# Transformer layer: modulated attention, then a routed top-two expert feed-forward block

A Trainium2 kernel in raw Bass, and a series of changes to it. Each change is traced through the code, then its result is given.

The kernel runs one transformer layer over four chunks of 512 tokens: a modulated layer norm, sixteen attention heads taken in pairs, an output projection, a second norm and a feed-forward block with two chosen experts per token. Each engine has its own instruction stream, and counting semaphores are all that orders one against another. The `aux` tensor is a ring of three PSUM banks: the tensor engine posts `fill` when fill number k is in bank `k % RING`, and the vector engine posts `freed` when it has consumed that fill. In the prologue, normalised tiles are transposed, modulated into `hT`, split into high parts (scalar engine) and low parts (vector engine), and projected for the first head. Storage is reused: `a_high` lies on the bytes of `x`, `a_low` on those of `hT`, and `xn` is a view of `sum_dve`.

## The inputs

The reference program's inputs, by name, type and shape:

~~~text
L0_attn_X: float32 [1, 2048, 128]
L0_attn_W_qkv: float32 [128, 3072]
L0_attn_W_out: float32 [1024, 128]
L0_ffn_Wg: float32 [128, 8]
L0_ffn_W1: float32 [8, 128, 256]
L0_ffn_W2: float32 [8, 128, 256]
L0_ffn_W3: float32 [8, 256, 128]
L0_c: float32 [1, 128]
L0_wmod: float32 [128, 768]
~~~

## The kernel

This version passes the check below. Parts that the changes do not touch are left out, as marked.

~~~python
from contextlib import ExitStack
import concourse.bass as bass
from concourse import mybir
F32 = mybir.dt.float32
F32R = mybir.dt.float32r
ALU = mybir.AluOpType
ACT = mybir.ActivationFunctionType
AX_X = mybir.AxisListType.X
P = 128
BANK = 512
HEADS = 16
DH = 64
EPS = 1e-5
NEVER = -3.0e38
TOP = 0.25
DVE_KTS = (11, 15)
POOL_ADDS = {kt: max(n, 1) for n, kt in enumerate(kt for kt in range(16) if kt not in DVE_KTS)}
POOL_PER_HALF = max(POOL_ADDS.values())
PT_RING = 4
RING = 3
NCHUNK = 4
KT = 16
STEPS = 2 * KT
DEN_AT = 3
OUT_AT = 11
PROJ_AT = (0, 2, 5, 7)
LAST_OUT_AT = 8
BACK_AT, NORM_AT, TURNED_AT, LOGITS_AT = 25, 28, 29, 30
SPLIT_HEAD_AT = 22
SPLIT_AT = 12
TURN_AT = 30
MAX_FILLS = 4 * KT
MAX_BLOCKS = (0,) * 9 + (3, 4, 2, 3, 4, 4, 4) + (2, 2, 4, 3, 3, 3, 3, 3, 3, 3, 3, 3, 3, 2, 0, 0)
assert sum(MAX_BLOCKS) == MAX_FILLS and len(MAX_BLOCKS) == STEPS
def aux_work(t, prepare, prior, prior_odd):
    kt = t % KT
    work = []
    if prepare and t in PROJ_AT:
        work.append(("project", PROJ_AT.index(t)))
    if kt == DEN_AT and prior:
        work.append(("sums", 0))
# ... lines 42 to 49 left out
def layer(nc, X, W_qkv, W_out, Wg, W1, W2, W3, C, Wmod, out):
    tokens, D = X.shape[1], X.shape[2]
    E, _, HID = W1.shape
    TT = tokens // P
    HH = HID // P
    PAIRS = HEADS // 2
    assert D == P and tokens == NCHUNK * BANK and HEADS * DH == W_out.shape[0] and HH == 2 and TT == KT
    FILLS_MOD, FILLS_LN = 1, TT // 4
    FILLS_PREP = NCHUNK + MAX_FILLS + 1
    def head_work(i, par, t):
        begins = isinstance(i, int) and i == 0
        ends = isinstance(i, int) and i == PAIRS - 1
        half = 2 * par + t // KT
        work = aux_work(t, not (ends and par == 1), not (begins and half == 0), half in (0, 3) and not (ends and half == 3))
        if ends and par == 1:
            work += {KT + LAST_OUT_AT: [("output", 0), ("output", 1)], BACK_AT: [("back", 0), ("back", 1)],
                     TURNED_AT: [("turned", 0), ("turned", 1)], LOGITS_AT: [("logits", 0)]}.get(t, [])
        return work
    FILLS_FIRST = sum(len(head_work(0, par, t)) for par in range(2) for t in range(STEPS))
    FILLS_TURN = sum(len(head_work(1, par, t)) for par in range(2) for t in range(STEPS))
    PROLOGUE = FILLS_MOD + FILLS_LN + FILLS_PREP
    TURNED = [FILLS_MOD + max(2 * c - 1, 0) for c in range(NCHUNK)]
    PROJECTED = [FILLS_MOD + min(2 * c + 2, 2 * NCHUNK - 1) for c in range(NCHUNK)]
    assert sorted(TURNED + PROJECTED) == list(range(FILLS_MOD, FILLS_MOD + 2 * NCHUNK))
    def turn_fills(i):
        if isinstance(i, int) and i == 0:
            return PROLOGUE
        return PROLOGUE + FILLS_FIRST - FILLS_TURN + FILLS_TURN * i
    LAST = turn_fills(PAIRS - 1) + sum(len(head_work(PAIRS - 1, par, t)) for par in range(2) for t in range(STEPS))
    HALF_TILES = TT // 2
    ctx = ExitStack()
    with ctx:
        def sb(name, shape, dt=F32):
            return ctx.enter_context(nc.sbuf_tensor(name, shape, dt))
        def sem(name):
            return ctx.enter_context(nc.semaphore(name))
        with nc.sbuf_tensor("a_high", [P, tokens], F32R) as a_high:
            pass
        x = sb("x", [P, TT, D])
        with nc.sbuf_tensor("a_low", [P, tokens], F32R) as a_low:
            pass
        hT = sb("hT", [P, tokens])
        khl = [sb(f"khl{n}", [P, tokens], F32R) for n in range(2)]
        kh1 = [sb(f"kh1{n}", [DH + 1, tokens], F32R) for n in range(2)]
# ... lines 94 to 97 left out
        w_qkv = probs[:, 0:3, :].rearrange("p a b -> p (a b)")
        w_v = w_qkv.rearrange("p (h j d) -> p j h d", j=3, d=DH)[:, 2, :, :]
        sum_pool = sb("sum_pool", [P, 2 * BANK])
        sum_dve = sb("sum_dve", [P, 2 * BANK])
        with nc.sbuf_tensor("w_v_parts", [P, 2, HEADS * DH], F32R) as w_v_parts:
            pass
        attn = sb("attn", [P, NCHUNK, BANK])
        y = sb("y", [P, tokens])
        rden = sb("rden", [P, BANK])
# ... lines 107 to 114 left out
        c_wide = sb("c_wide", [P, P])
        mods = sb("mods", [P, 8])
        modt = sb("modt", [P, 8])
        gb_row = sb("gb_row", [P, D])
        gb_tmp = sb("gb_tmp", [P, 2 * D])
        rank = sb("rank", [P, TT, E])
        stats = sb("stats", [P, TT, 6])
        mv = sb("mv", [P, TT, 2])
        rstd, var, std = sb("rstd", [P, TT]), sb("var", [P, TT]), sb("std", [P, TT])
        xn = sum_dve[:, :].rearrange("p (t n) -> p t n", n=D)
        max4 = sb("max4", [P, KT, NCHUNK])
        maxq = sb("maxq", [P, KT])
        neg_max = sb("neg_max", [KT, P], F32R)
        score = ctx.enter_context(nc.psum_tensor("score", [P, RING, BANK], F32))
        out_acc = ctx.enter_context(nc.psum_tensor("out_acc", [P, 2, BANK], F32))
        aux = ctx.enter_context(nc.psum_tensor("aux", [P, RING, BANK], F32))
        with nc.sbuf_tensor("v_all", [P, HEADS, KT * DH], F32) as v_all:
            pass
        with nc.sbuf_tensor("w1_w2", [P, 2, E, HID], F32) as w1_w2:
# ... lines 134 to 141 left out
        wg_sb = sb("wg", [P, E])[:, :]
        lg, lg2, key, hot1, hot2, comb = (sb(name, [P, TT, E]) for name in ("lg", "lg2", "key", "hot1", "hot2", "comb"))
        comb_j = sb("comb_j", [P, 4, E])[:, :, :]
        top1, top2, pick, dlt, wt1, wt2 = (sb(name, [P, TT]) for name in ("top1", "top2", "pick", "dlt", "wt1", "wt2"))
        xn2 = sb("xn2", [P, TT // 2, D])
        def ring_fill(k, moved):
            return aux[:, k % RING, :], k + moved - RING + 1 if k >= RING else moved, k + moved + 1
        def late_fill(k):
            return (aux, score)[k % 2][:, 2, :], LAST + max(k - 1, 0), LAST + k + 1
        modulation_in, x_in, w_qkv_in = sem("modulation_in"), sem("x_in"), sem("w_qkv_in")
        w_head_in = [sem("w_head_in0"), sem("w_head_in1")]
        v_in, wo_in, row_in, ffn_in = sem("v_in"), sem("wo_in"), sem("row_in"), sem("ffn_in")
# ... lines 154 to 162 left out
        v_ok = sem("v_ok")
        wv_high_ok = sem("wv_high_ok")
        wv_low_ok = sem("wv_low_ok")
        wh_high_ok = sem("wh_high_ok")
# ... lines 167 to 194 left out
        def pair_loop(eng, body):
            body(0)
            with eng.Fori(1, PAIRS - 1) as i:
                body(i)
            body(PAIRS - 1)
        def chunk_loop(eng, body):
            body(0)
            body(1)
            with eng.Fori(2, NCHUNK) as j:
                body(j)
        def is_number(j, block_number, n):
            return isinstance(j, int) and block_number == n
        def is_first(i):
            return isinstance(i, int) and i == 0
        def is_last(i):
            return isinstance(i, int) and i == PAIRS - 1
        @block.sync
        def _(sp):
            sp.dma_start(silu_c[:, 0:1], C.rearrange("a d -> d a")).then_inc(modulation_in, 16)
            sp.dma_start(wmod[:, :], Wmod).then_inc(modulation_in, 16)
            sp.dma_start(x[:, :, :], X[0].rearrange("(t p) c -> p t c", p=P)).then_inc(x_in, 16)
            sp.dma_start(w_qkv, W_qkv).then_inc(w_qkv_in, 16)
            for n in range(2):
                sp.dma_start(w_head[n][:, :], W_qkv[:, 3 * DH * n:3 * DH * n + 2 * DH]).then_inc(w_head_in[n], 16)
            def max_row(n):
                sp.dma_start(qlm[n][DH:DH + 1, :].bitcast(F32), neg_max[:, :].bitcast(F32)
                             ).then_inc(row_in, 16)
            sp.wait_ge(v_ok, 2 * TT)
            sp.dma_start(v_h[0][:, :, :].rearrange("p k d -> p (k d)"), v_all[:, 0, :]).then_inc(v_in, 16)
            sp.wait_ge(freed, PROLOGUE)
# ... lines 225 to 253 left out
            sp.dma_start(wg_sb, Wg).then_inc(ffn_in, 16)
            sp.wait_ge(wh_low_ok, HEADS)
            sp.dma_start(x[:, :, :], X[0].rearrange("(t p) c -> p t c", p=P)).then_inc(x_in, 16)
            sp.dma_start(w1_w2[:, 0, :, :], W1.rearrange("e c n -> c e n")).then_inc(ffn_in, 16)
# ... lines 258 to 260 left out
            def store(j):
                sp.wait_ge(moe_ok, E * j + E)
                sp.dma_start(out_chunks[bass.ds(j, 1), :, :, :].rearrange("j p t c -> (j p) t c"), moe
                             ).then_inc(stored, 16)
            chunk_loop(sp, store)
            sp.wait_ge(stored, 16 * NCHUNK)
        @block.gpsimd
        def _(pool):
# ... lines 269 to 287 left out
                            pool.wait_ge(sums_ok, 4 * i + half)
                        pool.tensor_tensor(sum_pool[:, :], probs[:, 0, :], probs[:, 1, :], ALU.add
                                           ).then_inc(pool_sum, 1)
            pair_loop(pool, body)
        @block.scalar
        def _(act):
            act.wait_ge(modulation_in, 32)
            act.activation(silu_c[:, 1:2], silu_c[:, 0:1], ACT.Exp, scale=-1.0).then_inc(exp_c, 1)
            act.wait_ge(var_ok, 1)
            act.sqrt(std[:, :], var[:, :]).then_inc(std_ok, 1)
            def high_parts(n, c, k, moved):
                cols = slice(c * BANK, (c + 1) * BANK)
                act.wait_ge(fill, k + moved + 1)
                act.copy(qhh[n][0:DH, cols], aux[0:DH, k % RING, :])
                act.copy(qhh[n][DH:P, cols], aux[0:DH, k % RING, :])
                act.copy(kh1[n][0:DH, cols], aux[DH:P, k % RING, :])
                act.copy(khl[n][0:DH, cols], aux[DH:P, k % RING, :]).then_inc(high_ok, 1)
            def head_weights_high(n):
                act.copy(w_head_high[:, :], w_head[n][:, :]).then_inc(wh_high_ok, 1)
            act.wait_ge(w_head_in[0], 16)
            head_weights_high(0)
            for c in range(NCHUNK + 1):
                if c < NCHUNK:
                    cols = slice(c * BANK, (c + 1) * BANK)
                    act.wait_ge(freed, TURNED[c] + 1)
                    act.copy(a_high[:, cols], hT[:, cols]).then_inc(h_high_ok, 1)
                if c > 0:
                    high_parts(0, c - 1, PROJECTED[c - 1], 0)
                if c == 1:
                    act.wait_ge(w_qkv_in, 16)
                    act.copy(w_v_parts[:, 0, :].rearrange("p (h d) -> p h d", d=DH), w_v).then_inc(wv_high_ok, 1)
            act.wait_ge(w_head_in[1], 16)
            head_weights_high(1)
            for n in range(2 * TT):
                t, g = divmod(n, 2)
                act.wait_ge(v_fill, n + 1)
                act.copy(v_all[:, 8 * g:8 * g + 8, DH * t:DH * (t + 1)],
                         score[:, n % RING, :].rearrange("p (h d) -> p h d", d=DH)).then_inc(v_ok, 1)
            def slot_free(i, half, kt):
                if is_first(i) and half == 0 and kt < PT_RING:
                    return
                act.wait_ge(pv_ok, 64 * i + 16 * half + kt - PT_RING + 1)
                old, before = (kt - PT_RING, 4 * i + half) if kt >= PT_RING else (kt - PT_RING + KT, 4 * i + half - 1)
                if old in POOL_ADDS:
                    act.wait_ge(pool_sum, POOL_PER_HALF * before + POOL_ADDS[old])
                else:
                    act.wait_ge(dve_sum, len(DVE_KTS) * before + DVE_KTS.index(old) + 1)
            def body(i):
                k, moved = 0, turn_fills(i)
                for par in range(2):
                    for t in range(STEPS):
                        for c in range(2):
# ... lines 340 to 345 left out
                        for what, n in head_work(i, par, t):
                            if what == "project":
                                high_parts(1 - par, n, k, moved)
                            k += 1
                        if not is_last(i) and t == SPLIT_HEAD_AT:
                            act.wait_ge(w_head_in[par], 16 * (i + 2))
                            head_weights_high(par)
                        if is_last(i) and par == 1:
                            if 0 <= t - SPLIT_AT < 2 * NCHUNK:
                                weights_high(t - SPLIT_AT)
                            if t == NORM_AT - 1:
# ... lines 357 to 362 left out
            def weights_high(n):
                cols = slice(BANK * (n % 4), BANK * (n % 4 + 1))
                act.wait_ge(ffn_in, 64)
                whole = w1_w2[:, n // 4, :, :].rearrange("p e n -> p (e n)")
                act.copy(w_highs[n // 4][:, cols], whole[:, cols]).then_inc(w_high_ok, 1)
            def tokens_high(c, done):
                cols = slice(BANK * c, BANK * (c + 1))
                act.wait_ge(freed, done)
                act.copy(h_high[:, cols], hT[:, cols]).then_inc(h_high_ok, 1)
            def root(f):
                tiles = slice(HALF_TILES * f, HALF_TILES * (f + 1))
                act.wait_ge(var_ok, 2 + f)
                act.sqrt(std[:, tiles], var[:, tiles]).then_inc(std_ok, 1)
            def exp_logits(f):
                tiles = slice(HALF_TILES * f, HALF_TILES * (f + 1))
                act.wait_ge(logits_ok, 1 + f)
                act.activation(wt2[:, tiles], dlt[:, tiles], ACT.Exp).then_inc(exp_ok, 1)
# ... lines 380 to 396 left out
        def _(dve):
            did = [0]
            def link(ins):
                did[0] += 1
                ins.then_inc(dve_did, 1)
                dve.wait_ge(dve_did, did[0])
            def normalise(t, to):
                dve.tensor_scalar(to, x[:, t, :], mv[:, t, 0:1], rstd[:, t:t + 1],
                                  ALU.subtract, ALU.mult).then_inc(tile_ok, 1)
            def variances(t0, t1):
                for t in range(t0, t1 - 1):
                    dve.bn_stats(stats[:, t, :], x[:, t, :])
                link(dve.bn_stats(stats[:, t1 - 1, :], x[:, t1 - 1, :]))
                for t in range(t0, t1 - 1):
                    dve.bn_aggr(mv[:, t, :], stats[:, t, :])
                link(dve.bn_aggr(mv[:, t1 - 1, :], stats[:, t1 - 1, :]))
                dve.tensor_scalar_add(var[:, t0:t1], mv[:, t0:t1, 1], EPS).then_inc(var_ok, 1)
            def inverse_roots(t0, t1, n):
                r, s, v = (a[:, t0:t1] for a in (rstd, std, var))
                dve.wait_ge(std_ok, n)
                link(dve.reciprocal(r, s))
                link(dve.tensor_tensor(s, r, r, ALU.mult))
                link(dve.tensor_tensor(s, s, v, ALU.mult))
                link(dve.tensor_scalar(s, s, -0.5, 1.5, ALU.mult, ALU.add))
                link(dve.tensor_tensor(r, r, s, ALU.mult))
            def modulate(c, place, shift, scale):
                bank, _, filled = place
                dve.wait_ge(fill, filled)
                dve.tensor_scalar(hT[:, c * BANK:(c + 1) * BANK], bank, mods[:, scale:scale + 1],
                                  mods[:, shift:shift + 1], ALU.mult, ALU.add).then_inc(freed, 1)
            def floor_gate(gate, tmp, size):
                link(dve.scalar_tensor_tensor(out=size, in0=gate, scalar=-1.0, in1=gate, op0=ALU.mult, op1=ALU.max))
                link(dve.tensor_scalar(tmp, gate, 0.0, 2.0, ALU.is_ge, ALU.mult))
                link(dve.tensor_scalar(size, size, TOP, None, ALU.max))
                link(dve.scalar_tensor_tensor(out=gate, in0=tmp, scalar=-1.0, in1=size, op0=ALU.add, op1=ALU.mult))
            for n in range(2):
                dve.memset(kh1[n][DH:DH + 1, :].bitcast(F32), 1.0)
            dve.wait_ge(exp_c, 1)
            link(dve.tensor_scalar_add(silu_c[:, 2:3], silu_c[:, 1:2], 1.0))
            link(dve.reciprocal(silu_c[:, 3:4], silu_c[:, 2:3]))
            link(dve.tensor_tensor(silu_c[:, 1:2], silu_c[:, 0:1], silu_c[:, 3:4], ALU.mult))
            dve.wait_ge(consts, 1)
            dve.tensor_scalar(c_wide[:, :], ones[:, :], silu_c[:, 1:2], None, ALU.mult).then_inc(silu_c_ok, 1)
            dve.wait_ge(x_in, 16)
            variances(0, TT)
            inverse_roots(0, TT, 1)
            for t in range(HALF_TILES):
                normalise(t, xn[:, t, :])
            dve.wait_ge(fill, 1)
            dve.tensor_copy(mods[:, 0:5], aux[:, 0, 0:5])
            dve.tensor_copy(gb_row[:, :], aux[:, 0, P:2 * P]).then_inc(freed, 1)
            dve.wait_ge(freed, 1)
            dve.tensor_scalar_add(mods[:, 1:2], mods[:, 1:2], 1.0)
            link(dve.tensor_scalar_add(mods[:, 4:5], mods[:, 4:5], 1.0))
            def split(n, c, k, chunks):
                cols = slice(c * BANK, (c + 1) * BANK)
                dve.wait_ge(high_ok, chunks)
                dve.tensor_tensor(qlm[n][0:DH, cols], aux[0:DH, k % RING, :], qhh[n][0:DH, cols].bitcast(F32),
                                  ALU.subtract)
                dve.tensor_tensor(khl[n][DH:P, cols], aux[DH:P, k % RING, :], khl[n][0:DH, cols].bitcast(F32),
                                  ALU.subtract).then_inc(freed, 1)
            def block_max(m, k, moved):
                tile, c = divmod(m, NCHUNK)
                dve.wait_ge(fill, k + moved + 1)
                dve.tensor_reduce(max4[:, tile, c:c + 1], aux[:, k % RING, :], AX_X, ALU.max).then_inc(freed, 1)
                if m == MAX_FILLS - 1:
                    dve.wait_ge(freed, k + moved + 1)
                    dve.tensor_reduce(maxq[:, :], max4[:, :, :], AX_X, ALU.max).then_inc(max_ok, 1)
            def negative_rows(k, moved, heads):
                dve.wait_ge(fill, k + moved + 1)
                if heads is not None:
                    dve.wait_ge(row_in, 16 * heads)
                dve.tensor_scalar(neg_max[:, :], aux[0:KT, k % RING, 0:P], -1.0, None, ALU.mult).then_inc(freed, 1)
            def head_weights_low(n, heads):
                dve.wait_ge(wh_high_ok, heads)
                dve.tensor_tensor(w_head_low[:, :], w_head[n][:, :], w_head_high[:, :].bitcast(F32), ALU.subtract
                                  ).then_inc(wh_low_ok, 1)
            head_weights_low(0, 1)
            for c in range(NCHUNK + 1):
                if c < NCHUNK:
                    modulate(c, ring_fill(TURNED[c], 0), 0, 1)
                    for t in range(4 * (c + 2), min(4 * (c + 3), TT)):
                        normalise(t, xn[:, t % HALF_TILES, :])
                if c < NCHUNK:
                    cols = slice(c * BANK, (c + 1) * BANK)
                    dve.wait_ge(h_high_ok, c + 1)
                    dve.tensor_tensor(a_low[:, cols], hT[:, cols], a_high[:, cols].bitcast(F32), ALU.subtract
                                      ).then_inc(h_low_ok, 1)
                if c > 0:
                    split(0, c - 1, PROJECTED[c - 1], c)
                if c == 2:
                    dve.wait_ge(wv_high_ok, 1)
                    dve.tensor_tensor(w_v_parts[:, 1, :].rearrange("p (h d) -> p h d", d=DH), w_v,
                                      w_v_parts[:, 0, :].bitcast(F32).rearrange("p (h d) -> p h d", d=DH),
                                      ALU.subtract).then_inc(wv_low_ok, 1)
            head_weights_low(1, 2)
            k = FILLS_MOD + FILLS_LN + NCHUNK
            for m in range(MAX_FILLS):
                block_max(m, k, 0)
                k += 1
            negative_rows(k, 0, None)
            floor_gate(mods[:, 2:3], modt[:, 0:1], modt[:, 1:2])
            floor_gate(gb_row[:, :], gb_tmp[:, 0:D], gb_tmp[:, D:2 * D])
            link(dve.memset(y[:, :], 0.0))
            def add_step(i, half, kt):
                n = len(DVE_KTS) * (4 * i + half) + DVE_KTS.index(kt)
                dve.wait_ge(expd, 128 * i + 32 * half + 2 * kt + 2)
                if kt == DVE_KTS[0]:
                    if not (is_first(i) and half == 0):
                        dve.wait_ge(sums_ok, 4 * i + half)
                    dve.tensor_copy(sum_dve[:, :], probs[:, kt % PT_RING, :]).then_inc(dve_sum, 1)
                else:
                    dve.wait_ge(dve_sum, n)
                    dve.tensor_tensor(sum_dve[:, :], sum_dve[:, :], probs[:, kt % PT_RING, :], ALU.add
                                      ).then_inc(dve_sum, 1)
            def add_pool(halves):
                dve.wait_ge(pool_sum, POOL_PER_HALF * halves)
                dve.wait_ge(dve_sum, len(DVE_KTS) * halves)
                dve.tensor_tensor(sum_dve[:, :], sum_dve[:, :], sum_pool[:, :], ALU.add).then_inc(sums_ok, 1)
            def take_sums(place):
                bank, _, filled = place
                dve.wait_ge(fill, filled)
                dve.tensor_copy(den, bank).then_inc(freed, 1)
            def divide(halves, half, part, taken):
                odd, f = divmod(half, 2)
                if part < 4:
                    if part == 0:
                        dve.wait_ge(freed, taken)
                    cols = slice(part * P, (part + 1) * P)
                    dve.reciprocal(rden[:, cols], den[:, cols]).then_inc(inverted, 1)
                elif part == 4:
                    dve.wait_ge(inverted, 4 * halves)
# ... lines 529 to 535 left out
            def add_output(c, place):
                bank, _, filled = place
                cols = slice(c * BANK, (c + 1) * BANK)
                dve.wait_ge(fill, filled)
                dve.tensor_tensor(y[:, cols], y[:, cols], bank, ALU.add).then_inc(freed, 1)
            def gate_output(f, done):
                dve.wait_ge(freed, done)
                for c in (2 * f, 2 * f + 1):
                    cols = slice(c * BANK, (c + 1) * BANK)
                    dve.tensor_scalar(y[:, cols], y[:, cols], mods[:, 2:3], None, ALU.mult).then_inc(tile_ok, 1)
            def residual(c, place):
                bank, _, filled = place
                dve.wait_ge(fill, filled)
                dve.wait_ge(x_in, 32)
                rows = x[:, 4 * c:4 * c + 4, :].rearrange("p t c -> p (t c)")
                dve.tensor_tensor(rows, rows, bank, ALU.add).then_inc(freed, 1)
            def second_variances(f, done):
                dve.wait_ge(freed, done)
                variances(HALF_TILES * f, HALF_TILES * (f + 1))
            def second_norm(f, n0, n1):
                if n0 == 0:
                    inverse_roots(HALF_TILES * f, HALF_TILES * (f + 1), 2 + f)
                for n in range(n0, n1):
                    normalise(HALF_TILES * f + n, xn2[:, n, :])
            def weights_low(n):
                cols = slice(BANK * (n % 4), BANK * (n % 4 + 1))
                dve.wait_ge(w_high_ok, n + 1)
                whole = w1_w2[:, n // 4, :, :].rearrange("p e n -> p (e n)")
                dve.tensor_tensor(w_lows[n // 4][:, cols], whole[:, cols], w_highs[n // 4][:, cols].bitcast(F32), ALU.subtract
                                  ).then_inc(w_low_ok, 1)
            def tokens_low(c):
                cols = slice(BANK * c, BANK * (c + 1))
                dve.wait_ge(h_high_ok, NCHUNK + c + 1)
                dve.tensor_tensor(h_low[:, cols], hT[:, cols], h_high[:, cols].bitcast(F32), ALU.subtract
                                  ).then_inc(h_low_ok, 1)
            def scale_w3():
                dve.wait_ge(ffn_in, 64)
                dve.tensor_tensor(w3_sb, w3_sb, gb_row[:, :].rearrange("p (o n) -> p o n", o=1)
                                  .to_broadcast([P, E * HH, D]), ALU.mult).then_inc(weights_ok, 1)
            def wide(column):
                return column.rearrange("p (t o) -> p t o", o=1).to_broadcast([P, HALF_TILES, E])
            def choose(f, logits, top, hot):
                tiles = slice(HALF_TILES * f, HALF_TILES * (f + 1))
                link(dve.tensor_reduce(top[:, tiles], logits[:, tiles, :], AX_X, ALU.max))
                link(dve.tensor_tensor(key[:, tiles, :], logits[:, tiles, :], wide(top[:, tiles]), ALU.is_equal))
                link(dve.tensor_tensor(key[:, tiles, :], key[:, tiles, :], rank[:, tiles, :], ALU.mult))
                link(dve.tensor_reduce(pick[:, tiles], key[:, tiles, :], AX_X, ALU.max))
                link(dve.tensor_tensor(hot[:, tiles, :], rank[:, tiles, :], wide(pick[:, tiles]), ALU.is_equal))
            def choose_first(f, place):
                bank, _, filled = place
                tiles = slice(HALF_TILES * f, HALF_TILES * (f + 1))
                dve.wait_ge(fill, filled)
                dve.tensor_copy(lg[:, tiles, :].rearrange("p t e -> p (t e)"), bank[:, 0:HALF_TILES * E]
                                ).then_inc(freed, 1)
                dve.wait_ge(freed, filled)
                dve.wait_ge(consts, 3 + E)
                choose(f, lg, top1, hot1)
            def choose_second(f):
                tiles = slice(HALF_TILES * f, HALF_TILES * (f + 1))
                link(dve.scalar_tensor_tensor(out=lg2[:, tiles, :], in0=hot1[:, tiles, :], scalar=NEVER,
                                              in1=lg[:, tiles, :], op0=ALU.mult, op1=ALU.add))
                choose(f, lg2, top2, hot2)
                dve.tensor_tensor(dlt[:, tiles], top2[:, tiles], top1[:, tiles], ALU.subtract).then_inc(logits_ok, 1)
            def expert_weights(f):
                tiles = slice(HALF_TILES * f, HALF_TILES * (f + 1))
                w1, w2, d = wt1[:, tiles], wt2[:, tiles], dlt[:, tiles]
                h1, h2 = hot1[:, tiles, :], hot2[:, tiles, :]
                dve.wait_ge(exp_ok, 1 + f)
                link(dve.tensor_scalar_add(d, w2, 1.0))
                link(dve.reciprocal(w1, d))
                link(dve.tensor_tensor(w2, w2, w1, ALU.mult))
                link(dve.tensor_tensor(h1, h1, wide(w1), ALU.mult))
                link(dve.tensor_tensor(h2, h2, wide(w2), ALU.mult))
                dve.tensor_tensor(comb[:, tiles, :], h1, h2, ALU.add).then_inc(weights_ok, 1)
# ... lines 610 to 670 left out
            def late(n):
# ... lines 672 to 696 left out
                elif n in (19, 20):
                    modulate(2 + n - 19, late_fill(5 + n - 19), 3, 4)
                elif n == 22:
                    choose_first(1, late_fill(7))
# ... lines 701 to 708 left out
                def begin():
                    if not is_first(j):
                        dve.wait_ge(stored, 16 * j)
                    dve.wait_ge(weights_ok, 2 if isinstance(j, int) else 3)
                    dve.tensor_copy(moe, x[:, bass.ds(4 * j, 4), :]).then_inc(chunk_ok, 1)
                    dve.tensor_copy(comb_j, comb[:, bass.ds(4 * j, 4), :]).then_inc(chunk_ok, 1)
                    dve.wait_ge(chunk_ok, 2 * j + 2)
                def add_expert(e):
                    dve.wait_ge(down_ok, E * j + e + 1)
                    if not (is_first(j) and e == 0):
                        dve.wait_ge(moe_ok, E * j + e)
                    for t in range(4):
                        ins = dve.scalar_tensor_tensor(out=moe[:, t, :], in0=out_acc[:, e % 2, P * t:P * (t + 1)],
                                                       scalar=comb_j[:, t, e:e + 1], in1=moe[:, t, :],
                                                       op0=ALU.mult, op1=ALU.add)
                    ins.then_inc(moe_ok, 1)
# ... lines 725 to 740 left out
        def _(pe):
# ... lines 742 to 746 left out
            def bank_free(k, moved=0):
                if k >= RING:
                    pe.wait_ge(freed, k + moved - RING + 1)
                elif k == 0:
                    pe.wait_ge(freed, moved)
            def turn_chunk(q):
                bank_free(TURNED[q])
                for t in range(4 * q, 4 * q + 4):
                    pe.wait_ge(tile_ok, t + 1)
                    mm = pe.transpose(aux[:, TURNED[q] % RING, P * (t % 4):P * (t % 4 + 1)], xn[:, t % HALF_TILES, :],
                                      ident[:, :])
                mm.then_inc(fill, 1)
            def three_products(o, still, still_cols, moving, moving_cols):
                pe.matmul(o, still[0][:, still_cols], moving[0][:, moving_cols], start=True, stop=False)
                pe.matmul(o, still[0][:, still_cols], moving[1][:, moving_cols], start=False, stop=False)
                return pe.matmul(o, still[1][:, still_cols], moving[0][:, moving_cols], start=False, stop=True)
            def all_v(t, g):
                n = 2 * t + g
                if n >= RING:
                    pe.wait_ge(v_ok, n - RING + 1)
                if n == 0:
                    pe.wait_ge(wv_low_ok, 1)
                three_products(score[:, n % RING, :], (a_high, a_low), slice(P * t, P * (t + 1)),
                               (w_v_parts[:, 0, :], w_v_parts[:, 1, :]), slice(BANK * g, BANK * (g + 1))
                               ).then_inc(v_fill, 1)
            def project(n, c, k, moved):
                bank_free(k, moved)
                three_products(aux[:, k % RING, :], (w_head_high, w_head_low), slice(0, 2 * DH),
                               (a_high, a_low), slice(c * BANK, (c + 1) * BANK)).then_inc(fill, 1)
            def query_scores(n, m, k, moved):
                tile, c = divmod(m, NCHUNK)
                bank_free(k, moved)
                if m == 0:
                    pe.wait_ge(freed, k + moved)
                pe.matmul(aux[:, k % RING, :], qhh[n][:, P * tile:P * (tile + 1)], khl[n][:, c * BANK:(c + 1) * BANK],
                          start=True, stop=True).then_inc(fill, 1)
            def turn_maxima(k, moved, heads):
                bank_free(k, moved)
                pe.wait_ge(max_ok, heads)
                pe.transpose(aux[0:KT, k % RING, 0:P], maxq[:, :], ident[:, :]).then_inc(fill, 1)
            pe.wait_ge(consts, 3 + E)
            for c in range(NCHUNK + 1):
                if c < NCHUNK:
                    turn_chunk(c)
                if c > 0:
                    if c == 1:
                        pe.wait_ge(wh_low_ok, 1)
                    pe.wait_ge(h_low_ok, c)
                    project(0, c - 1, PROJECTED[c - 1], 0)
            k = FILLS_MOD + 2 * NCHUNK
            for m in range(MAX_FILLS):
                if m % 2 == 0:
                    all_v(*divmod(m // 2, 2))
                query_scores(0, m, k, 0)
                k += 1
            turn_maxima(k, 0, 1)
            def scores(i, par, t, c):
                f, kt = divmod(t, KT)
                n = 64 * par + 2 * t + c
                keys = slice(P * kt, P * (kt + 1))
                if is_first(i) and n < 2:
                    pe.wait_ge(v_ok, 2 * TT - 1 + n)
                if t == 0 and c == 0:
                    pe.wait_ge(row_in, 16 * (2 * i + par + 1))
                if n >= RING:
                    pe.wait_ge(expd, 128 * i + n - RING + 1)
                elif n < 2 and not is_first(i):
                    pe.wait_ge(expd, 128 * i + n - 1)
                cols = slice(BANK * (2 * f + c), BANK * (2 * f + c + 1))
                o = score[:, n % RING, :]
                pe.matmul(o, khl[par][:, keys], qhh[par][:, cols], start=True, stop=False)
                pe.matmul(o, kh1[par][:, keys], qlm[par][:, cols], start=False, stop=True).then_inc(scored, 1)
            def values(i, par, t):
                f, kt = divmod(t, KT)
                if t == 0:
                    pe.wait_ge(v_in, 16 * (2 * i + par + 1))
                pe.wait_ge(expd, 128 * i + 64 * par + 2 * t + 2)
                if kt == 0 and not (is_first(i) and par == 0):
                    pe.wait_ge(normed, 4 * i + 2 * par + f - 1)
                for c in range(2):
                    mm = pe.matmul(out_acc[DH * c:DH * (c + 1), f, :], v_h[par][:, kt, :],
                                   probs[:, t % PT_RING, BANK * (c ^ par):BANK * ((c ^ par) + 1)],
                                   start=(kt == 0), stop=(kt == KT - 1))
                mm.then_inc(pv_ok, 1)
            def sum_keys(halves, odd, place):
                bank, free, _ = place
                pe.wait_ge(freed, free)
                pe.wait_ge(sums_ok, halves)
                for c in range(2):
                    mm = pe.matmul(bank[DH * c:DH * (c + 1), :], ones[:, 0:DH],
                                   sum_dve[:, BANK * (c ^ odd):BANK * ((c ^ odd) + 1)], start=True, stop=True)
                mm.then_inc(fill, 1)
            def project_out(f, n, place, halves, pairs):
                bank, free, _ = place
                pe.wait_ge(freed, free)
                if n == 0:
                    pe.wait_ge(normed, halves)
                    pe.wait_ge(wo_in, 64 * pairs)
                pe.matmul(bank, wo_pair[:, n, :], attn[:, 2 * f + n, :], start=True, stop=True).then_inc(fill, 1)
            READY = [TT + (2 + HALF_TILES) * f for f in range(2)]
            def back(f, n, place):
                bank, free, _ = place
                pe.wait_ge(freed, free)
                pe.wait_ge(tile_ok, READY[f] + n + 1)
                c = 2 * f + n
                for t in range(4):
                    mm = pe.transpose(bank[:, P * t:P * (t + 1)], y[:, c * BANK + P * t:c * BANK + P * (t + 1)],
                                      ident[:, :])
                mm.then_inc(fill, 1)
            def turned(f, n, place):
                bank, free, _ = place
                pe.wait_ge(freed, free)
                for t in range(4):
                    pe.wait_ge(tile_ok, READY[f] + 2 + 4 * n + t + 1)
                    mm = pe.transpose(bank[:, P * t:P * (t + 1)], xn2[:, 4 * n + t, :], ident[:, :])
                mm.then_inc(fill, 1)
            def gate_logits(f, place):
                bank, _, filled = place
                if f == 0:
                    pe.wait_ge(ffn_in, 64)
                pe.wait_ge(freed, filled - 1)
                for t in range(HALF_TILES):
                    tile = HALF_TILES * f + t
                    mm = pe.matmul(bank[:, E * t:E * (t + 1)], hT[:, P * tile:P * (tile + 1)], wg_sb,
                                   start=True, stop=True)
                mm.then_inc(fill, 1)
            def auxiliary(i, par, t, what, n, k, moved):
                half = 2 * par + t // KT
                if what == "project":
                    if n == 0:
                        pe.wait_ge(wh_low_ok, 2 * i + par + 2)
                    project(1 - par, n, k, moved)
                elif what == "sums":
                    sum_keys(4 * i + half, ((half - 1) % 4) // 2, ring_fill(k, moved))
                elif what == "output":
                    project_out((half - 1) % 2, n, ring_fill(k, moved), 4 * i + half, i + par)
                elif what == "maximum":
                    query_scores(1 - par, n, k, moved)
# ... lines 885 to 914 left out
            pe.wait_ge(freed, LAST)
            pe.wait_ge(w_low_ok, 2 * NCHUNK)
            def late(n):
                if n == 3:
# ... lines 919 to 929 left out
            def experts(j):
# ... lines 931 to 943 left out
                for b in range(E * HH):
# ... lines 945 to 947 left out
                    if b == 0:
                        pe.wait_ge(h_low_ok, NCHUNK + (j + 1 if isinstance(j, int) else NCHUNK))
                    tokens = bass.ds(BANK * j, BANK)
                    units = slice(P * b, P * (b + 1))
# ... lines 952 to 960 left out
INPUTS = ["L0_attn_X", "L0_attn_W_qkv", "L0_attn_W_out", "L0_ffn_Wg", "L0_ffn_W1", "L0_ffn_W2", "L0_ffn_W3",
          "L0_c", "L0_wmod"]
def kernel(**inputs):
# ... lines 964 to 968 left out
    for name in INPUTS:
# ... lines 970 to 974 left out
        args.append(nc.dram_tensor(name + "_dram", a.shape, mybir.dt.from_np(a.dtype), kind="ExternalInput").ap())
    out = nc.dram_tensor("out_dram", inputs["L0_attn_X"].shape, F32, kind="ExternalOutput").ap()
# ... lines 977 to 980 left out
~~~

## The check

Each version is built for the chip and then run in the instruction-level simulator with its race detector on. The run must end, and the outputs must be finite and agree with the reference within bounds. A version can fail by a data race (a PSUM bank conflict among them), a semaphore race, a deadlock, NaN or inf, wrong values, a read of memory that it has not written, or a refusal by the build. The simulator fills memory that was never written with NaN and refuses most reads of bytes that still belong to an earlier tile.

## Change 1, to the kernel above

~~~diff
--- before.py
+++ after.py
@@ -447,7 +447,7 @@
             dve.tensor_copy(gb_row[:, :], aux[:, 0, P:2 * P]).then_inc(freed, 1)
             dve.wait_ge(freed, 1)
             dve.tensor_scalar_add(mods[:, 1:2], mods[:, 1:2], 1.0)
-            link(dve.tensor_scalar_add(mods[:, 4:5], mods[:, 4:5], 1.0))
+            dve.tensor_scalar_add(mods[:, 4:5], mods[:, 4:5], 1.0)
             def split(n, c, k, chunks):
                 cols = slice(c * BANK, (c + 1) * BANK)
                 dve.wait_ge(high_ok, chunks)
~~~

The change issues the add of 1.0 to `mods[:, 4:5]` without `link`, so that add no longer increments `dve_did` and no wait on it follows. Two things are to be checked: whether the add to `mods[:, 1:2]` is known complete before the first `modulate` reads that column, and whether the add to `mods[:, 4:5]` is known complete before the late `modulate` calls read it.

After `dve.wait_ge(freed, 1)` the vector engine issues the add to `mods[:, 1:2]` and then the add to `mods[:, 4:5]`, neither with an increment. `head_weights_low(0, 1)` follows and waits for `wh_high_ok` 1, which the scalar engine posts once `w_head_in[0]` has arrived. The first `modulate` waits for `fill` 2, posted by `turn_chunk(0)`, whose vector-side waits are `tile_ok` 1 to 4 from `normalise` calls ahead of both adds. Neither wait reaches past the copies counted by `freed`, so `modulate` reads `mods[:, 1:2]` as its scale with the write unordered: a data race.

`mods[:, 4:5]` is read by `modulate(2 + n - 19, late_fill(5 + n - 19), 3, 4)`. Before that, `floor_gate` and `link(dve.memset(y[:, :], 0.0))` wait on their own `dve_did` counts in a strict FIFO queue, which covers the add; this place holds.

The Trainium skill's "VectorE: DVE Perf Modes" page reports that one intervening Vector operation removed such a stale read. Two lie between here, so by that measurement a chip may show no harm, but the check's rule is broken.

Verdict: it fails with a data race.

Result: the version failed with a data race.

~~~text
RaceCondition: Single-core race (core 0)
READ(mods) without proper synchronization with prior op WRITE(mods) which is DVE instruction #55, but this READ is only synchronized with DVE instructions through #54.
Prior Instruction I-3119 : DVE TensorScalarPtr wait:S[freed]>=1 out=[dt.float32@mods_set+1:[[8, 128], [1, 1]]] in=[dt.float32@mods_set+1:[[8, 128], [1, 1]], 1] op0=AluOpType.add reverse0=False op1=AluOpType.bypass reverse1=False apply_transpose=False is_tensor_scalar_addr=False is_scalar_tensor_tensor=False is_tensor_tensor_scan=False negate_second_output=False 
[cut]
~~~

## Change 2, to the kernel above

~~~diff
--- before.py
+++ after.py
@@ -440,14 +440,23 @@
             dve.wait_ge(x_in, 16)
             variances(0, TT)
             inverse_roots(0, TT, 1)
-            for t in range(HALF_TILES):
+            for t in range(4):
                 normalise(t, xn[:, t, :])
             dve.wait_ge(fill, 1)
             dve.tensor_copy(mods[:, 0:5], aux[:, 0, 0:5])
             dve.tensor_copy(gb_row[:, :], aux[:, 0, P:2 * P]).then_inc(freed, 1)
             dve.wait_ge(freed, 1)
             dve.tensor_scalar_add(mods[:, 1:2], mods[:, 1:2], 1.0)
-            link(dve.tensor_scalar_add(mods[:, 4:5], mods[:, 4:5], 1.0))
+            dve.tensor_scalar_add(mods[:, 4:5], mods[:, 4:5], 1.0)
+            floor_gate(mods[:, 2:3], modt[:, 0:1], modt[:, 1:2])
+            floor_gate(gb_row[:, :], gb_tmp[:, 0:D], gb_tmp[:, D:2 * D])
+            k = FILLS_MOD
+            for q in range(NCHUNK):
+                modulate(q, ring_fill(k + q, 0), 0, 1)
+                for t in range(4 * (q + 1), min(4 * (q + 2), TT)):
+                    normalise(t, xn[:, t % 4, :])
+            k += FILLS_LN
+            dve.memset(y[:, :], 0.0)
             def split(n, c, k, chunks):
                 cols = slice(c * BANK, (c + 1) * BANK)
                 dve.wait_ge(high_ok, chunks)
~~~

The change normalises four tiles first, adds gate flooring, a four-chunk `modulate` loop and a memset of `y` ahead of the existing prologue code, and drops one `link`. Two things are to be checked: whether every `fill` count awaited in the new loop is reachable without later vector work, and whether the `xn` slots written with `t % 4` are those `turn_chunk` reads.

The new loop has `k = FILLS_MOD`, which is 1, so its four `modulate` calls await `fill` 2, 3, 4 and 5. Counts 2 and 3 come from `turn_chunk(0)` and `turn_chunk(1)`, which need `tile_ok` 8; the first four `normalise` calls and the four after `modulate` of chunk 0 supply it. Count 4 belongs to `project(0, c - 1, PROJECTED[c - 1], 0)`, behind `pe.wait_ge(wh_low_ok, 1)`. That increment is made by `head_weights_low(0, 1)`, queued on the vector engine after the loop, so the third `modulate` could never proceed.

An earlier fault is met first. `turn_chunk(1)` transposes `xn[:, t % HALF_TILES, :]` for tiles 4 to 7, slots 4 to 7. The shortened first loop fills slots 0 to 3 only, and tiles 4 to 7 now go to `xn[:, t % 4, :]`, slots 0 to 3 again, while still posting `tile_ok` 5 to 8.

The tensor engine's waits therefore pass, and it transposes unwritten slots, which hold NaN, into all four column blocks of `aux` bank 2. The second `modulate` takes `fill` 3 and reads that whole bank as NaN, one step before the third would park.

Verdict: it produces NaN or inf.

Result: the version produced NaN or inf.

~~~text
NonfiniteError: aux has 65536 nan elements, 100%
~~~

## Change 3, to the kernel above

~~~diff
--- before.py
+++ after.py
@@ -68,8 +68,8 @@
     FILLS_FIRST = sum(len(head_work(0, par, t)) for par in range(2) for t in range(STEPS))
     FILLS_TURN = sum(len(head_work(1, par, t)) for par in range(2) for t in range(STEPS))
     PROLOGUE = FILLS_MOD + FILLS_LN + FILLS_PREP
-    TURNED = [FILLS_MOD + max(2 * c - 1, 0) for c in range(NCHUNK)]
-    PROJECTED = [FILLS_MOD + min(2 * c + 2, 2 * NCHUNK - 1) for c in range(NCHUNK)]
+    TURNED = [FILLS_MOD + n for n in (0, 1, 2, 4)]
+    PROJECTED = [FILLS_MOD + n for n in (3, 5, 6, 7)]
     assert sorted(TURNED + PROJECTED) == list(range(FILLS_MOD, FILLS_MOD + 2 * NCHUNK))
     def turn_fills(i):
         if isinstance(i, int) and i == 0:
@@ -306,16 +306,19 @@
                 act.copy(w_head_high[:, :], w_head[n][:, :]).then_inc(wh_high_ok, 1)
             act.wait_ge(w_head_in[0], 16)
             head_weights_high(0)
-            for c in range(NCHUNK + 1):
-                if c < NCHUNK:
-                    cols = slice(c * BANK, (c + 1) * BANK)
-                    act.wait_ge(freed, TURNED[c] + 1)
-                    act.copy(a_high[:, cols], hT[:, cols]).then_inc(h_high_ok, 1)
-                if c > 0:
-                    high_parts(0, c - 1, PROJECTED[c - 1], 0)
-                if c == 1:
-                    act.wait_ge(w_qkv_in, 16)
-                    act.copy(w_v_parts[:, 0, :].rearrange("p (h d) -> p h d", d=DH), w_v).then_inc(wv_high_ok, 1)
+            def first_high(c):
+                cols = slice(c * BANK, (c + 1) * BANK)
+                act.wait_ge(freed, TURNED[c] + 1)
+                act.copy(a_high[:, cols], hT[:, cols]).then_inc(h_high_ok, 1)
+            for c in range(3):
+                first_high(c)
+            high_parts(0, 0, PROJECTED[0], 0)
+            first_high(3)
+            high_parts(0, 1, PROJECTED[1], 0)
+            high_parts(0, 2, PROJECTED[2], 0)
+            act.wait_ge(w_qkv_in, 16)
+            act.copy(w_v_parts[:, 0, :].rearrange("p (h d) -> p h d", d=DH), w_v).then_inc(wv_high_ok, 1)
+            high_parts(0, 3, PROJECTED[3], 0)
             act.wait_ge(w_head_in[1], 16)
             head_weights_high(1)
             for n in range(2 * TT):
@@ -472,23 +475,33 @@
                 dve.tensor_tensor(w_head_low[:, :], w_head[n][:, :], w_head_high[:, :].bitcast(F32), ALU.subtract
                                   ).then_inc(wh_low_ok, 1)
             head_weights_low(0, 1)
-            for c in range(NCHUNK + 1):
-                if c < NCHUNK:
-                    modulate(c, ring_fill(TURNED[c], 0), 0, 1)
-                    for t in range(4 * (c + 2), min(4 * (c + 3), TT)):
-                        normalise(t, xn[:, t % HALF_TILES, :])
-                if c < NCHUNK:
-                    cols = slice(c * BANK, (c + 1) * BANK)
-                    dve.wait_ge(h_high_ok, c + 1)
-                    dve.tensor_tensor(a_low[:, cols], hT[:, cols], a_high[:, cols].bitcast(F32), ALU.subtract
-                                      ).then_inc(h_low_ok, 1)
-                if c > 0:
-                    split(0, c - 1, PROJECTED[c - 1], c)
-                if c == 2:
-                    dve.wait_ge(wv_high_ok, 1)
-                    dve.tensor_tensor(w_v_parts[:, 1, :].rearrange("p (h d) -> p h d", d=DH), w_v,
-                                      w_v_parts[:, 0, :].bitcast(F32).rearrange("p (h d) -> p h d", d=DH),
-                                      ALU.subtract).then_inc(wv_low_ok, 1)
+            def tokens_turned(c):
+                modulate(c, ring_fill(TURNED[c], 0), 0, 1)
+                for t in range(4 * (c + 2), min(4 * (c + 3), TT)):
+                    normalise(t, xn[:, t % HALF_TILES, :])
+            def first_low(c):
+                cols = slice(c * BANK, (c + 1) * BANK)
+                dve.wait_ge(h_high_ok, c + 1)
+                dve.tensor_tensor(a_low[:, cols], hT[:, cols], a_high[:, cols].bitcast(F32), ALU.subtract
+                                  ).then_inc(h_low_ok, 1)
+            def first_split(c):
+                split(0, c, PROJECTED[c], c + 1)
+            tokens_turned(0)
+            first_low(0)
+            tokens_turned(1)
+            tokens_turned(2)
+            first_low(1)
+            first_split(0)
+            tokens_turned(3)
+            first_low(2)
+            first_split(1)
+            first_low(3)
+            first_split(2)
+            dve.wait_ge(wv_high_ok, 1)
+            dve.tensor_tensor(w_v_parts[:, 1, :].rearrange("p (h d) -> p h d", d=DH), w_v,
+                              w_v_parts[:, 0, :].bitcast(F32).rearrange("p (h d) -> p h d", d=DH),
+                              ALU.subtract).then_inc(wv_low_ok, 1)
+            first_split(3)
             head_weights_low(1, 2)
             k = FILLS_MOD + FILLS_LN + NCHUNK
             for m in range(MAX_FILLS):
~~~

The change renumbers `TURNED` and `PROJECTED` and reorders the scalar and vector prologues to suit, leaving the tensor engine's prologue loop as it stands. Two things are to be checked: whether the tensor engine increments `fill` in the order of the new ring numbers, and whether the vector engine's `freed` increments release each `aux` bank before `bank_free` lets it be refilled.

The new numbers give `TURNED` 1, 2, 3, 5 and `PROJECTED` 4, 6, 7, 8. The tensor loop still issues `turn_chunk(0)`, `turn_chunk(1)`, `project` of chunk 0, then `turn_chunk(2)`. Its increments raise `fill` to 2 for ring number 1, 3 for number 2, 4 for number 4 (bank 1) and 5 for number 3 (bank 0), so numbers 3 and 4 are posted in swapped order.

On the vector engine `tokens_turned(2)` calls `modulate` with `ring_fill(3, 0)`: bank 0, `filled` 4. Count 4 is met by the projection into bank 1, while the transposes of `turn_chunk(2)` into bank 0 come after it. Nothing orders those writes before the `modulate` read of `aux[:, 0, :]`. The Trainium skill's "PSUM — Partial Sum Buffer" page says the hardware neither arbitrates nor stalls such a pair, so a chip can be harmed too.

The release side holds by its counts. The vector engine frees numbers 1, 2, 3, 4 in that order; ring number 4 waits for `freed` 2, number 3 for `freed` 1 and number 6 for `freed` 4. The missing order is from fill to read.

Verdict: it fails with a data race.

Result: the version failed with a data race.

~~~text
PsumBankConflict: PSUM bank conflict (core 0): DVE READ(aux) and the earlier PE WRITE(aux) both use PSUM bank 5, partitions 0-31, and nothing orders them: the earlier instruction is PE instruction #21 and engine DVE is only synchronized with PE instructions through #18. Two engines may not access one 2048-byte PSUM bank within the same 32-partition quadrant at the same time, reads included and whether or not their bytes overlap (here partitions 0-127 on PE and 0-127 on DVE): the bank is one single-ported RAM per partition and the hardware does not arbitrate. On trn2 the NEFF runs to completion and NRT reports TRAINIUM_NC_ERROR_TYPE_PSUM_COLLISION (NRT_EXEC_COMPLETED_WITH_ERR, code 1004), a colliding read can return corrupted data and a colliding Activation or DVE write is mostly dropped; measured for every pairing of a PE write, an Activation read or write and a DVE read or write in one block, clean across quadrants and across banks. Order the two with a semaphore wait, or put them on different banks. (neuron-cc's scheduler fences such pairs, in a pass concourse does not run; Tile serializes the accesses to each PSUM bank.)
[cut]
~~~

## Change 4, to the kernel above

~~~diff
--- before.py
+++ after.py
@@ -68,8 +68,8 @@
     FILLS_FIRST = sum(len(head_work(0, par, t)) for par in range(2) for t in range(STEPS))
     FILLS_TURN = sum(len(head_work(1, par, t)) for par in range(2) for t in range(STEPS))
     PROLOGUE = FILLS_MOD + FILLS_LN + FILLS_PREP
-    TURNED = [FILLS_MOD + max(2 * c - 1, 0) for c in range(NCHUNK)]
-    PROJECTED = [FILLS_MOD + min(2 * c + 2, 2 * NCHUNK - 1) for c in range(NCHUNK)]
+    TURNED = [FILLS_MOD + n for n in (0, 1, 2, 4)]
+    PROJECTED = [FILLS_MOD + n for n in (3, 5, 6, 7)]
     assert sorted(TURNED + PROJECTED) == list(range(FILLS_MOD, FILLS_MOD + 2 * NCHUNK))
     def turn_fills(i):
         if isinstance(i, int) and i == 0:
@@ -472,23 +472,33 @@
                 dve.tensor_tensor(w_head_low[:, :], w_head[n][:, :], w_head_high[:, :].bitcast(F32), ALU.subtract
                                   ).then_inc(wh_low_ok, 1)
             head_weights_low(0, 1)
-            for c in range(NCHUNK + 1):
-                if c < NCHUNK:
-                    modulate(c, ring_fill(TURNED[c], 0), 0, 1)
-                    for t in range(4 * (c + 2), min(4 * (c + 3), TT)):
-                        normalise(t, xn[:, t % HALF_TILES, :])
-                if c < NCHUNK:
-                    cols = slice(c * BANK, (c + 1) * BANK)
-                    dve.wait_ge(h_high_ok, c + 1)
-                    dve.tensor_tensor(a_low[:, cols], hT[:, cols], a_high[:, cols].bitcast(F32), ALU.subtract
-                                      ).then_inc(h_low_ok, 1)
-                if c > 0:
-                    split(0, c - 1, PROJECTED[c - 1], c)
-                if c == 2:
-                    dve.wait_ge(wv_high_ok, 1)
-                    dve.tensor_tensor(w_v_parts[:, 1, :].rearrange("p (h d) -> p h d", d=DH), w_v,
-                                      w_v_parts[:, 0, :].bitcast(F32).rearrange("p (h d) -> p h d", d=DH),
-                                      ALU.subtract).then_inc(wv_low_ok, 1)
+            def tokens_turned(c):
+                modulate(c, ring_fill(TURNED[c], 0), 0, 1)
+                for t in range(4 * (c + 2), min(4 * (c + 3), TT)):
+                    normalise(t, xn[:, t % HALF_TILES, :])
+            def first_low(c):
+                cols = slice(c * BANK, (c + 1) * BANK)
+                dve.wait_ge(h_high_ok, c + 1)
+                dve.tensor_tensor(a_low[:, cols], hT[:, cols], a_high[:, cols].bitcast(F32), ALU.subtract
+                                  ).then_inc(h_low_ok, 1)
+            def first_split(c):
+                split(0, c, PROJECTED[c], c + 1)
+            tokens_turned(0)
+            first_low(0)
+            tokens_turned(1)
+            tokens_turned(2)
+            first_low(1)
+            first_split(0)
+            tokens_turned(3)
+            first_low(2)
+            first_split(1)
+            first_low(3)
+            first_split(2)
+            dve.wait_ge(wv_high_ok, 1)
+            dve.tensor_tensor(w_v_parts[:, 1, :].rearrange("p (h d) -> p h d", d=DH), w_v,
+                              w_v_parts[:, 0, :].bitcast(F32).rearrange("p (h d) -> p h d", d=DH),
+                              ALU.subtract).then_inc(wv_low_ok, 1)
+            first_split(3)
             head_weights_low(1, 2)
             k = FILLS_MOD + FILLS_LN + NCHUNK
             for m in range(MAX_FILLS):
@@ -785,14 +795,16 @@
                 pe.wait_ge(max_ok, heads)
                 pe.transpose(aux[0:KT, k % RING, 0:P], maxq[:, :], ident[:, :]).then_inc(fill, 1)
             pe.wait_ge(consts, 3 + E)
-            for c in range(NCHUNK + 1):
-                if c < NCHUNK:
-                    turn_chunk(c)
-                if c > 0:
-                    if c == 1:
-                        pe.wait_ge(wh_low_ok, 1)
-                    pe.wait_ge(h_low_ok, c)
-                    project(0, c - 1, PROJECTED[c - 1], 0)
+            def first_project(c):
+                pe.wait_ge(h_low_ok, c + 1)
+                project(0, c, PROJECTED[c], 0)
+            for c in range(3):
+                turn_chunk(c)
+            pe.wait_ge(wh_low_ok, 1)
+            first_project(0)
+            turn_chunk(3)
+            for c in range(1, NCHUNK):
+                first_project(c)
             k = FILLS_MOD + 2 * NCHUNK
             for m in range(MAX_FILLS):
                 if m % 2 == 0:
~~~

The change renumbers `TURNED` and `PROJECTED` and reorders the vector and tensor prologues to suit, leaving the scalar engine's prologue loop as it stands. Two things are to be checked: whether the scalar loop's waits on `freed` and `fill` can all be met before the vector engine needs its `h_high_ok` and `high_ok` counts, and whether `fill` and `freed` both advance in ring order.

The scalar loop copies `a_high` chunks after `freed` 2, 3, 4, 6 and runs `high_parts` after `fill` 5, 7, 8, 9, in the order copy 0, copy 1, parts 0, copy 2, parts 1, copy 3, parts 2, parts 3. The first three `modulate` calls post `freed` 2 to 4; they need `fill` 2 to 4 and, of the scalar loop's counts, only `h_high_ok` 1. `fill` 5 needs `h_low_ok` 1, from copy 0. Parts 0 then releases `first_split(0)`, after which `modulate` of chunk 3 posts `freed` 6; its `fill` 6 needs `freed` 3 and `tile_ok` 16. `fill` 7, 8 and 9 need `h_low_ok` 2, 3 and 4, from copies 1, 2 and 3. Each need points to an earlier scalar step, so no circle forms.

The tensor engine issues transposes 0, 1, 2, projection 0, transpose 3, projections 1, 2, 3: ring numbers 1 to 8 in order. The vector engine consumes `modulate` 0, 1, 2, `first_split(0)`, `modulate` 3, then splits 1, 2, 3: again 1 to 8. Both counters name the fill that each wait means, and `bank_free` protects each bank.

Verdict: it passes the check.

Result: the version passed the check.
